# A change to a kernel

A Trainium2 kernel in raw Bass. Each change is traced through the code before it is run; then its result is given, and at the end why.

## The inputs

The reference program's inputs, by name, type and shape:

~~~text
x: float32 [4096, 128]
adj: float32 [4096, 4096]
L0_gnn_W1: float32 [64, 128]
L0_gnn_W2: float32 [64, 64]
L0_gnn_W3: float32 [64, 128]
L0_gnn_U1: float32 [2, 128, 128]
L0_gnn_U2: float32 [2, 128, 128]
L0_gnn_ln_g: float32 [128]
L0_gnn_ln_b: float32 [128]
~~~

## The kernel

This version passes the check below. Parts that the changes do not touch are left out, as marked.

~~~python
import math
from contextlib import ExitStack
import concourse.bass as bass
from concourse import mybir
FP32 = mybir.dt.float32
FP32R = mybir.dt.float32r
BF16 = mybir.dt.bfloat16
INT32 = mybir.dt.int32
ALU = mybir.AluOpType
ACT = mybir.ActivationFunctionType
AX = mybir.AxisListType
def gnn_kernel(
# ... lines 13 to 25 left out
):
    N, D = x.shape
    DA = w1.shape[0]
    STEPS = u1T.shape[1]
    P = 128
    T = N // P
    BI = adjT.shape[3]
    NB = N // BI
    TB = BI // P
    JT = N // P
    UNIT = 1024
    NU = N // UNIT
    UB = TB * NU
    MU = JT // 2
# ... lines 40 to 45 left out
    RING = 4
    JQ = JT // 8
    PARTS = JT // JQ
# ... lines 49 to 70 left out
    with ctx:
# ... lines 72 to 75 left out
        def sem(name):
            return ctx.enter_context(nc.semaphore(name))
# ... lines 78 to 83 left out
        xn = sb("xn", [P, T, D])
# ... lines 85 to 87 left out
        xaT = sb("xaT", [D, N])
        kA = sb("kA", [P, N], FP32R)
        kB = sb("kB", [DA + 2, N], FP32R)
        mq = sb("mq", [P, 2, 2, BI], FP32R)
        qA, qB = mq[:, 0, 0, :], mq[:, 0, 1, :]
        adj_in = sb("adj_in", [P, RING, JQ, BI])
# ... lines 94 to 99 left out
        t1 = sb("t1", [P, TB, D])
        t2 = sb("t2", [P, TB, D])
        wq = sb("wq", [D, P])
        wk = sb("wk", [D, P])
        w1_sb = sb("w1_sb", [DA, D])
        w2T_sb = sb("w2T_sb", [DA, DA])
        u_sb = sb("u_sb", [D, 2, STEPS, D])
        gain = sb("gain", [P, D])
        shift = sb("shift", [P, D])
        ident = sb("ident", [P, P])
        ones = sb("ones", [P, P])
        before = sb("before", [P, P])
# ... lines 112 to 206 left out
        rowexp = adj_in[:].rearrange("p (h r) a b -> p h (r a b)", h=2)
        first_exp = xa[:].rearrange("p t d -> p (t d)")
        natural = adj_in[:].rearrange("p (h r) a b -> p h (r a b)", h=2)
        flowT = z[:].rearrange("p t d -> p (t d)")
        NAT = N // 4
        NAT_LAG = 6
        ZT = TB // 2
        rest_in = ebuf[:, 0:N // UNIT, :].rearrange("p a b -> p (a b)").rearrange("p (k c e) -> p c k e", k=8, c=N // CHUNK)
        spare = xf[:].rearrange("p (a t) d -> p a (t d)", a=N // UNIT)
# ... lines 216 to 221 left out
        rest = ebuf[:, 0:N // UNIT, :].rearrange("p a b -> p (a b)")
        psL = [pb(f"psL{b}", [P, UNIT]) for b in range(3)]
        psO = pb("psO", [P, BI])
        psT = pb("psT", [P, TB, D])
        psQ = psT[:].rearrange("p t d -> p (t d)")
        psS = psQ
# ... lines 228 to 233 stand in the diff
        chain_p = sem("chain_p")
        w_ps, w_sb = sem("w_ps"), sem("w_sb")
        chain_v = sem("chain_v")
        stats_v = sem("stats_v")
# ... lines 238 to 245 stand in the diff
            names += ["listed", "cut_out", "counted"]
            names += ["h_gid", "h_x", "h_ref", "h_xt", "h_xts", "h_q", "h_qhi", "h_qlo",
# ... lines 248 to 250 left out
            if s == 0:
                names += ["h_l", "h_exp", "h_done", "m_l_ps", "m_exp_done"]
                names += ["r_n_ps", "r_n_sb", "m_n_ps", "m_y_sb", "m_yt_ps", "m_yt_sb", "xa_out"]
                names += ["sum_act", "sum_dve", "xf_scaled"]
            else:
# ... lines 256 to 268 stand in the diff
            return 1 if k == units - 1 and units % 3 == 1 else k % 3
        def user_before(k, units):
            before = [b for b in range(-units, k) if buffer(b % units, units) == buffer(k, units)]
            return before[-1]
# ... lines 273 to 283 stand in the diff
            end = flow_window(a)[1]
            fitting = [unit for unit in range(end + 1, NB * UB) if 4 <= unit % UB <= 8]
            return fitting[0] if fitting else None
# ... lines 287 to 292 stand in the diff
                for u in range(MU):
# ... lines 294 to 308 left out
        def features(s):
            return xn if s == 0 else xa
        def flows(s):
# ... lines 312 to 319 stand in the diff
            sp.wait_ge(ready, 1)
            for s in range(STEPS):
                sp.dma_start(list_dram[s].rearrange("(p t) c -> p (t c)", p=P), fresh[:]).then_inc(wiped, 16)
            for s in range(STEPS):
                g = S[s]
                def rank_store(i):
# ... lines 326 to 328 left out
                    with nc.allow_non_contiguous_dma(reason="cuts go out in row order"):
                        sp.dma_start(cut_dram[s][bass.ds(i * BI, BI), :].rearrange("(t p) o -> p (t o)", p=P),
# ... lines 331 to 334 left out
                        for dst, src in ((norm_dram, norm), (top_dram, top_exp)):
                            sp.dma_start(dst[s].rearrange("(p t) o -> p (t o)", p=P)[:, rows],
                                         src[:, rows]).then_inc(over, 16)
                def rank_loads(i, first, ended):
                    for r in range(PARTS):
                        if r == 1 and ended is not None:
                            rank_store(ended)
                        if not (first and r < RING):
                            sp.wait_ge(g["adj_used"], i * PARTS + r - RING + 1)
                        elif s > 0:
                            sp.wait_ge(S[0]["sum_act"], 2 * (T - 1 + r // 2))
                            sp.wait_ge(S[0]["sum_dve"], 2 * (T - 1 + r // 2))
                        sp.dma_start(adj_in[:, r % RING], adjT[i, :, r * JQ:(r + 1) * JQ, :]).then_inc(g["adj_in"][r % RING], 16)
                def flow_load(n):
                    if n >= RING:
                        sp.wait_ge(g["adj_used"], n - RING + 1)
                    sp.dma_start(adj_in[:, n % RING], adjT[n // PARTS, :, bass.ds(n % PARTS * JQ, JQ), :]).then_inc(g["adj_in"][n % RING], 16)
                if s == 0:
# ... lines 353 to 361 left out
                    for dst in (ref_dram, top_dram[1]):
                        sp.dma_start(dst.rearrange("(p t) o -> p (t o)", p=P), ones[:, 0:T]).then_inc(S[1]["cut_late"], 16)
# ... lines 364 to 372 left out
                def mix_loads(i, first):
# ... lines 374 to 376 left out
                    sp.dma_start(cutA[DA:DA + 1, :], rows).then_inc(g["cut_in"], 16)
                    sp.dma_start(cutA[DA + 1:DA + 2, :], rows).then_inc(g["cut_in"], 16)
                    sp.dma_start(cutB[DA + 1:DA + 2, :], rows).then_inc(g["cut_in"], 16)
                if s == 0:
# ... lines 381 to 394 left out
                    sp.wait_ge(g["adj_used"], NB * PARTS)
# ... lines 396 to 403 left out
                else:
# ... lines 405 to 415 left out
                    def result_store(r, i):
                        sp.wait_ge(g["res_sb"], r * NB + i + 1)
                        sp.dma_start(out[i * BI:(i + 1) * BI, :].rearrange("(t p) d -> p t d", p=P),
                                     t1[:]).then_inc(stored, 16)
# ... lines 420 to 430 left out
        def _(pool):
            n = 0
            def link(ins):
                nonlocal n
                n += 1
                ins.then_inc(pool_c, 1)
                pool.wait_ge(pool_c, n)
# ... lines 438 to 455 left out
            link(nc.gpsimd.iota(sign[DA:DA + 2, :], pattern=[[0, 1]], base=1, channel_multiplier=-2,
                                allow_small_or_imprecise_dtypes=True))
            link(nc.gpsimd.memset(power[:], -0.5))
            pool.sem_inc(ready, 1)
# ... lines 460 to 469 stand in the diff
                        last = nc.gpsimd.tensor_tensor(square, square, ident[:], ALU.add)
                        last.then_inc(g["self_in"], 1)
                def add_x(i, h):
                    pool.wait_ge(g["r_zo_sb"], 2 * i + h + 1)
                    pool.sem_inc(met, 1)
                    rows = slice(i * TB + h * ZT, i * TB + (h + 1) * ZT)
                    nc.gpsimd.tensor_tensor(t2[:, 0:ZT, :], t2[:, 0:ZT, :], xn[:, rows, :], ALU.add).then_inc(g["r_zx_sb"], 1)
# ... lines 477 to 515 left out
                else:
                    add_self(0)
                    pool.wait_ge(S[s - 1]["xa_out"], 16 * NB)
# ... lines 519 to 578 left out
                else:
# ... lines 580 to 601 left out
                    def add_rows(r, i):
                        pool.wait_ge(g["centred"], r * NB + i + 1)
                        pool.sem_inc(met, 1)
                        chained(nc.gpsimd.tensor_tensor(t1[:], t1[:], gain[:].unsqueeze(1).to_broadcast([P, TB, D]), ALU.mult))
                        chained(nc.gpsimd.tensor_tensor(t1[:], t1[:], shift[:].unsqueeze(1).to_broadcast([P, TB, D]), ALU.add))
# ... lines 607 to 613 stand in the diff
                    with pool.Fori(0, sweeps) as r:
                        pool.sem_clear(chain_p)
# ... lines 616 to 628 left out
        def _(pe):
            pe.wait_ge(loaded_first, 16 * LOADS_FIRST)
            nc.tensor.matmul(psQ[:, 0:DA], w1_sb[:], w2T_sb[:], start=True, stop=True).then_inc(w_ps, 1)
            pe.wait_ge(w_sb, 1)
            pe.wait_ge(ready, 2)
# ... lines 634 to 648 stand in the diff
                        c = (i * TB + t) * P
                        last = nc.tensor.transpose(psT[:, t, :], flowT[:, c:c + P], ident[:])
                    last.then_inc(g["r_n_ps"], 1)
                def z_terms(i, h):
# ... lines 653 to 655 left out
                    for e in range(ZT):
# ... lines 657 to 660 left out
                        last = nc.tensor.matmul(psT[:, 2 * e + 1, :], xaT[:, c:c + P], u_sb[:, 1, 0, :], start=True, stop=True)
# ... lines 662 to 672 left out
                def rank_q(i):
                    nc.tensor.matmul(psQ, wq[:], xaT[:, cols(i)], start=True, stop=True).then_inc(g["r_q_ps"], 1)
# ... lines 675 to 681 stand in the diff
                                            start=(j == 0), stop=(j == JT - 1))
                    if j % JQ == JQ - 1:
                        last.then_inc(g["adj_used"], 1)
                def rank_block(i, prev, more, turn):
                    def adj_with(k):
# ... lines 687 to 694 stand in the diff
                            pe.wait_ge(g["r_q_lo2"], i + 1)
                        for u in range(NU):
                            k = t * NU + u
                            if k == UB - 2 and more:
                                if prev is not None:
                                    pe.wait_ge(g["st_tally"], prev + 1)
# ... lines 701 to 706 stand in the diff
                                nc.tensor.matmul(o, qA[:, t * P:(t + 1) * P], kA[:, c:c + BI], start=True, stop=False)
                                last = nc.tensor.matmul(o, qB[0:DA + 2, t * P:(t + 1) * P], kB[0:DA + 2, c:c + BI],
                                                        start=False, stop=True)
                            last.then_inc(g["r_l_ps"], 1)
                            if prev is not None:
                                if k == slot(2, UB):
                                    pe.wait_ge(g["r_q_lo2"], i + 1)
                                if s == 0 and i * UB + k in ROWS_AT:
                                    to_rows(ROWS_AT[i * UB + k])
                                if s > 0 and k == slot(3, UB):
                                    z_terms(prev, 0)
                                if s > 0 and k == slot(8, UB):
                                    z_terms(prev, 1)
                                if k == slot(12, UB):
# ... lines 721 to 723 left out
                                    else:
                                        pe.wait_ge(g["r_z_sb"], 2 * prev + 2)
# ... lines 726 to 731 stand in the diff
                                    adj_part(a, j)
                            else:
                                if k == 1:
# ... lines 735 to 740 stand in the diff
                def tile_rows(r, c):
                    pe.wait_ge(g["h_x"], r * (PT * 16) + (c + 1) * 16)
                    nc.tensor.transpose(psT[:, 0, :], xgs[:, tile_slot(c), :], ident[:]).then_inc(g["h_xt"], 1)
                def tile_q(r, c):
                    pe.wait_ge(g["h_xts"], r * PT + c + 1)
                    nc.tensor.matmul(psQ[:, 0:P], wq[:], xgT[:], start=True, stop=True).then_inc(g["h_q"], 1)
                def tile_logits(r, c, n, bank):
                    if n == 0:
                        pe.wait_ge(g["h_qlo"], r * PT + c + 1)
                    for hb in range(2):
                        cc = (n * 2 + hb) * BI
                        o = psL[bank][:, hb * BI:(hb + 1) * BI]
                        nc.tensor.matmul(o, hqA, kA[:, cc:cc + BI], start=True, stop=False)
                        last = nc.tensor.matmul(o, hqB[0:DA + 2, :], kB[0:DA + 2, cc:cc + BI], start=False, stop=True)
                    last.then_inc(g["slot_full"], 1)
                def ranks(i):
# ... lines 757 to 766 stand in the diff
                    for j in range(0, RING * JQ // 2):
                        adj_part(FLOWS, j)
# ... lines 769 to 778 left out
                if s == 0:
                    to_rows(FLOWS - 1)
                    for j in range(RING * JQ // 2, RING * JQ):
                        adj_part(FLOWS, j)
# ... lines 783 to 786 left out
                if s == 0:
                    tiles = pe.value_load(count[0:1, 0:1], min_val=1, max_val=T)
                    def prepare_q(n):
# ... lines 790 to 792 left out
                        nc.tensor.matmul(psQ[:, 0:P], wq[:], oT[:, 0:P], start=True, stop=True).then_inc(g["h_q"], 1)
# ... lines 794 to 804 left out
                    pe.wait_ge(g["r_n_sb"], FLOWS)
# ... lines 806 to 823 left out
                    def mix_q(i):
                        nc.tensor.matmul(psQ, wq[:], xaT[:, cols(i)], start=True, stop=True).then_inc(g["m_q_ps"], 1)
                    def mix_block(i, prev, more):
                        def logits(u):
                            if not (prev is None and user_before(u, MU) < 0):
                                pe.wait_ge(g["m_exp_done"], i * MU + user_before(u, MU) + 1)
                            for hb in range(2):
                                j = 2 * u + hb
                                o = psL[buffer(u, MU)][:, hb * BI:(hb + 1) * BI]
                                nc.tensor.matmul(o, kA[:, j * P:(j + 1) * P], mqA(i), start=True, stop=False)
                                last = nc.tensor.matmul(o, kB[:, j * P:(j + 1) * P], mqB(i, slice(0, DA + 2)),
# ... lines 835 to 837 left out
                        for u in range(MU):
                            logits(u)
                            if u >= LAG:
                                if u == LAG and prev is not None:
                                    pe.wait_ge(g["m_o_sb"], i)
                                weigh(i, u - LAG)
                            elif prev is not None:
                                weigh(prev, MU - LAG + u)
                            if prev is not None:
                                if u == slot(3, MU):
# ... lines 848 to 857 stand in the diff
                            j = 2 * u + hb
                            last = nc.tensor.matmul(psO[:], xs[:, j, :], ekept[:, u % 2, hb * BI:(hb + 1) * BI],
                                                    start=(j == 0), stop=(j == JT - 1))
                        last.then_inc(g["mixed"], 1)
                    LAG = 2
                    mix_q(0)
                    mix_block(0, None, True)
# ... lines 865 to 873 stand in the diff
                    sweeps = pe.value_load(count[0:1, 0:1], min_val=1, max_val=SWEEPS)
# ... lines 875 to 879 left out
                    def mix_q(r, i):
                        nc.tensor.matmul(psQ, wq[:], xaT[:, cols(i)], start=True, stop=True).then_inc(g["m_q_ps"], 1)
                    def mix_logits(r, i, u):
                        w = SLOT["mix", i * MU + u]
                        slot_free(r, w)
                        for hb in range(2):
                            j = 2 * u + hb
                            o = psL[w % 3][:, hb * BI:(hb + 1) * BI]
                            nc.tensor.matmul(o, kA[:, j * P:(j + 1) * P], mqA(i), start=True, stop=False)
                            last = nc.tensor.matmul(o, kB[:, j * P:(j + 1) * P], mqB(i, slice(0, DA + 2)),
# ... lines 890 to 941 left out
                    with pe.Fori(0, sweeps) as r:
                        pe.wait_ge(g["h_qlo"], r * PT + 2)
                        pe.wait_ge(g["h_read"], r * PT + 1)
                        mix_q(r, 0)
# ... lines 946 to 958 left out
        def _(act):
            act.wait_ge(w_ps, 1)
            nc.scalar.copy(wq[:, 0:DA], psQ[:, 0:DA])
            nc.scalar.copy(wq[:, DA:P], psQ[:, 0:DA]).then_inc(w_sb, 1)
# ... lines 963 to 973 stand in the diff
                def rank_o_copy(i):
                    act.wait_ge(g["adj_used"], i * PARTS + PARTS)
                    nc.scalar.copy(flowT[:, i * BI:(i + 1) * BI] if s == 0 else oT[:], psO[:]).then_inc(g["r_o_sb"], 1)
                def rows_copy(i):
                    act.wait_ge(g["r_n_ps"], i + 1)
                    nc.scalar.copy(xf[:, i * TB:(i + 1) * TB, :], psT[:]).then_inc(g["r_n_sb"], 1)
                def other_copy(i, h):
# ... lines 981 to 983 left out
                    nc.scalar.copy(t2[:, 0:ZT, :], z_pair[:, :, 1, :]).then_inc(g["r_zo_sb"], 1)
                def mix_o_copy(i):
                    act.wait_ge(g["mixed"], i * MU + MU)
                    nc.scalar.copy(oT[:], psO[:]).then_inc(g["m_o_sb"], 1)
                def xaT_copy(i):
                    act.wait_ge(g["m_yt_ps"], i + 1)
                    nc.scalar.copy(xaT[:, cols(i)], psQ).then_inc(g["m_yt_sb"], 1)
                def add_rows(i, n):
                    t, q = n // 4, n % 4
                    if q % 2 == 0:
                        act.wait_ge(g["nat_in"][t % 2], i * (TB * 8) + 16 * (t // 2 + 1))
                        piece = natural[:, t % 2, q * NAT:(q + 1) * NAT]
                        nc.scalar.activation(piece, piece, ACT.Copy,
                                             accum_out=rowsum[:, bass.ds(i * TB + t, 1), q]).then_inc(g["sum_act"], 1)
# ... lines 998 to 1005 left out
                def rank_block(i, prev, more, turn):
                    for t in range(TB):
                        for u in range(NU):
                            k = t * NU + u
                            if prev is not None and k == slot(4, UB):
                                stats_prob(prev)
                            act.wait_ge(g["umax"], i * UB + k + 1)
                            ps = psL[(turn + k) % 3]
                            nc.scalar.activation(ps[:], ps[:], ACT.Exp, bias=umax[:, bass.ds(i * UB + k, 1)],
                                                 scale=1.0, accum_out=usum[:, bass.ds(i * UB + k, 1)]).then_inc(g["r_exp_done"], 1)
                            if k == UB - 4 and more:
                                q_hi(g["r_q_ps"], g["r_q_hi"], i + 1, 0, TB - 1)
                            if s > 0 and k == UB - 2:
                                rank_o_copy(i)
                            if s == 0 and i * UB + k in OVER_AT:
                                rank_o_copy(OVER_AT[i * UB + k])
                            if k == UB - 1 and more:
                                q_hi(g["r_q_ps"], g["r_q_hi2"], i + 1, TB - 1, TB)
                            if s == 0 and i * UB + k - 1 in ROWS_AT:
                                rows_copy(ROWS_AT[i * UB + k - 1])
                            if prev is not None:
                                if s > 0 and k in (slot(3, UB), slot(8, UB)):
                                    other_copy(prev, 0 if k == slot(3, UB) else 1)
                                if k == slot(10, UB):
                                    stats_half(prev)
                def tile_rows_copy(r, c):
                    act.wait_ge(g["h_xt"], r * PT + c + 1)
                    nc.scalar.copy(xgT[:], psT[:, 0, :]).then_inc(g["h_xts"], 1)
                def tile_q_hi(r, c):
                    act.wait_ge(g["h_q"], r * PT + c + 1)
                    nc.scalar.copy(hqA, psQ[:, 0:P]).then_inc(g["h_qhi"], 1)
                def tile_exp(r, c, n, bank, ready_at):
                    if n == 0:
                        act.wait_ge(g["h_ref"], r * (PT * 32) + (c + 1) * 32)
                    act.wait_ge(g["slot_full"], ready_at)
                    st = tile_slot(c)
# ... lines 1042 to 1052 stand in the diff
                    for n in range(2):
                        tile_exp(0, 0, n, n % 3, n + 1)
# ... lines 1055 to 1059 left out
                if s == 0:
                    rows_copy(FLOWS - 1)
# ... lines 1062 to 1065 left out
                if s == 0:
                    tiles = act.value_load(count[0:1, 0:1], min_val=1, max_val=T)
                    def prepare_q(n):
                        act.wait_ge(g["h_xt"], n + 1)
                        nc.scalar.copy(oT[:, 0:P], psT[:, 0, :]).then_inc(g["h_xts"], 1)
                        act.wait_ge(g["h_q"], n + 1)
                        nc.scalar.copy(qA[:, 0:P], psQ[:, 0:P]).then_inc(g["h_qhi"], 1)
# ... lines 1073 to 1093 left out
                    def mix_block(i, prev, more):
                        for u in range(MU):
                            act.wait_ge(g["m_l_ps"], i * MU + u + 1)
                            if not (prev is None and u < 2):
                                act.wait_ge(g["masked"], i * MU + u - 1)
                            nc.scalar.activation(eraw[:, u % 2, :], psL[buffer(u, MU)][:], ACT.Exp).then_inc(g["m_exp_done"], 1)
                            if prev is not None and u == 1:
                                mix_o_copy(prev)
                            if prev is not None and u == slot(5, MU):
                                xaT_copy(prev)
                            if u >= NAT_LAG:
                                add_rows(i, u - NAT_LAG)
                            elif prev is not None:
# ... lines 1107 to 1112 stand in the diff
                    mix_q_hi(0)
                    mix_block(0, None, True)
# ... lines 1115 to 1124 stand in the diff
                        st = tile_slot(c)
                        act.wait_ge(g["h_mid"], r * PT + c + 1)
# ... lines 1127 to 1130 left out
                    def mix_exp(r, n):
# ... lines 1132 to 1135 left out
                        nc.scalar.activation(raw_unit(n), psL[w % 3][:], ACT.Exp).then_inc(g["slot_read"], 1)
                    def mix_o_copy(r, i):
                        act.wait_ge(g["mixed"], r * (NB * MU) + (i + 1) * MU)
                        nc.scalar.copy(oT[:], psO[:]).then_inc(g["m_o_sb"], 1)
                    def mix_q_hi(r, i):
                        act.wait_ge(g["m_q_ps"], r * NB + i + 1)
                        nc.scalar.copy(mqA(i), psQ).then_inc(g["m_q_hi"], 1)
                    def centre(r, i, ln):
                        act.wait_ge(g["rstd_sb"], r * (NB * 2) + i * 2 + ln + 1)
                        if ln == 0:
                            act.wait_ge(stored, r * (NB * 16) + i * 16 + 16)
                        for t in range(TB):
                            last = nc.scalar.activation(t1[:, t, :], (yn if ln == 0 else t1)[:, t, :], ACT.Identity,
                                                        bias=offset[:, t:t + 1], scale=rstd[:, t:t + 1])
                        last.then_inc(g["centred"] if ln == 0 else g["res_sb"], 1)
                    def sweep_block(r, i):
                        p, c = i // 2, i // 2 + 2
                        ahead = i % 2 == 0 and p < PAIRS - 2
                        for u in range(MU):
                            mix_exp(r, i * MU + u)
                            if u == 10 and i > 0:
                                centre(r, i - 1, 0)
                            if u == 15 and i > 0:
                                centre(r, i - 1, 1)
# ... lines 1160 to 1177 left out
                    with act.Fori(0, sweeps) as r:
                        mix_q_hi(r, 0)
# ... lines 1180 to 1192 stand in the diff
            sorting = [0]
# ... lines 1194 to 1197 left out
            def link(ins):
                linked[0] += 1
                ins.then_inc(chain_v, 1)
                dve.wait_ge(chain_v, linked[0])
            def arrived(sem_, value):
                dve.wait_ge(sem_, value)
                dve.sem_inc(chain_v, 1)
                linked[0] += 1
# ... lines 1206 to 1212 left out
            v.memset(t1[:], 1.0)
# ... lines 1214 to 1216 left out
            link(v.tensor_copy(kB[DA:DA + 2, :].rearrange("p (b c) -> p b c", c=BI),
                               t1[DA:DA + 2, :, :].rearrange("p t d -> p (t d)").unsqueeze(1).to_broadcast([2, NB, BI])))
            for s in range(STEPS):
                g = S[s]
                top, rel, prob, cum, keep = sorted_views(s)
                restart, TOP = restarts[s], TOPS[s]
                SORTS = 2 * TOP // 8
# ... lines 1224 to 1234 stand in the diff
                    dve.wait_ge(hi, i + 1)
                    c = slice(first * P, last * P)
                    v.tensor_tensor(qB[0:DA, c], psQ[0:DA, c], qA[0:DA, c].bitcast(FP32), ALU.subtract).then_inc(lo, 1)
# ... lines 1238 to 1251 left out
                def rel_step(i, n):
                    if n == 0:
                        return v.tensor_copy(mx[:], top[:, :, 0])
                    if n == 1:
                        return v.tensor_tensor(rel[:], top[:], bc(mx[:], TOP), ALU.subtract)
# ... lines 1257 to 1364 left out
                def tile_q_lo(r, c):
                    dve.wait_ge(g["h_qhi"], r * PT + c + 1)
                    v.tensor_tensor(hqB[0:DA, :], psQ[0:DA, 0:P], hqA[0:DA, :].bitcast(FP32), ALU.subtract).then_inc(g["h_qlo"], 1)
                def sort_over():
                    dve.wait_ge(sorted_v, sorting[0])
                def rank_block(i, prev, more, turn):
# ... lines 1371 to 1375 left out
                    for t in range(TB):
                        for u in range(NU):
# ... lines 1378 to 1385 left out
                            for c in range(CU):
# ... lines 1387 to 1398 left out
                                if prev is not None:
# ... lines 1400 to 1403 left out
                            if s > 0 and prev is not None and k in (slot(5, UB), slot(10, UB)):
                                z_rows(prev, 0 if k == slot(5, UB) else 1)
                            if u == NU - 1:
                                sort_over()
                                if t == 0 and prev is not None:
# ... lines 1409 to 1411 left out
                            if prev is not None and k == UB - 3:
# ... lines 1413 to 1416 left out
                            if k == UB - 3 and more:
# ... lines 1418 to 1430 stand in the diff
                    sort_step(TB - 1, n)
# ... lines 1432 to 1449 left out
                if s == 0:
                    tiles = dve.value_load(count[0:1, 0:1], min_val=1, max_val=T)
                    def prepare(n):
                        dve.wait_ge(g["h_qhi"], n + 1)
                        v.tensor_tensor(qB[0:DA, 0:P], psQ[0:DA, 0:P], qA[0:DA, 0:P].bitcast(FP32), ALU.subtract).then_inc(g["h_qlo"], 1)
# ... lines 1455 to 1591 left out
                    def add_rows(i, n):
                        t, q = n // 4, n % 4
                        if q % 2 == 1:
                            dve.wait_ge(g["nat_in"][t % 2], i * (TB * 8) + 16 * (t // 2 + 1))
                            v.tensor_reduce(rowsum[:, bass.ds(i * TB + t, 1), q], natural[:, t % 2, q * NAT:(q + 1) * NAT],
                                            AX.X, ALU.add).then_inc(g["sum_dve"], 1)
                    def scale_rows(i):
                        tiles_ = bass.ds(i * TB, TB)
                        dve.wait_ge(g["sum_act"], i * (2 * TB) + 2 * TB)
                        arrived(g["sum_dve"], i * (2 * TB) + 2 * TB)
# ... lines 1602 to 1604 left out
                        v.tensor_tensor(xf[:, tiles_, :], xf[:, tiles_, :], bc(rinv[:, tiles_], D), ALU.mult).then_inc(g["xf_scaled"], 1)
                    def mix_block(i, prev, more):
                        fresh_chain()
                        for u in range(MU):
                            dve.wait_ge(g["m_exp_done"], i * MU + u + 1)
                            if not (prev is None and u < 2):
# ... lines 1611 to 1613 left out
                            if prev is not None:
                                if u == slot(4, MU):
                                    attend_y(prev)
                                if u == NAT_LAG + 1:
                                    scale_rows(prev)
                            if u >= NAT_LAG:
                                add_rows(i, u - NAT_LAG)
                            elif prev is not None:
# ... lines 1622 to 1627 stand in the diff
                    mix_block(0, None, True)
# ... lines 1629 to 1637 stand in the diff
                    largest = top_sb[:, 0:NEXT]
                    factor = [math.exp(SPAN / 2 ** k) for k in range(FINE + 1)]
                    def tile_begin(r, c, exps_at):
                        st = tile_slot(c)
                        arrived(g["slot_read"], exps_at)
# ... lines 1643 to 1765 left out
                    def cut_rows(r, i):
# ... lines 1767 to 1770 left out
                        link(v.scalar_tensor_tensor(out=mqB(i, slice(DA, DA + 2)), in0=cuth[DA:DA + 2, :].bitcast(FP32), scalar=sign[DA:DA + 2, :],
                                                    in1=cutB[DA:DA + 2, :], op0=ALU.mult, op1=ALU.add))
# ... lines 1773 to 1780 left out
                    def spread(rows):
                        for t in range(TB):
                            last = v.bn_stats(parts[:, t, :], rows[:, t, :])
                        link(last)
                        for t in range(TB):
                            last = v.bn_aggr(moments[:, t, :], parts[:, t, :])
                        link(last)
                        v.tensor_scalar(nmean[:], moments[:, :, 0], -1.0, None, ALU.mult)
                        v.tensor_scalar(var[:], moments[:, :, 1], LN_EPS, None, ALU.add).then_inc(g["var_sb"], 1)
                    def z_add(r, i):
                        arrived(g["m_z_ps"], r * NB + i + 1)
                        link(v.tensor_tensor(t2[:], psT[:], bc(norm[:, i * TB:(i + 1) * TB], D), ALU.mult))
# ... lines 1793 to 1800 stand in the diff
                        if n == 8:
# ... lines 1802 to 1849 left out
                    link(v.memset(cutB[DA:DA + 1, :], 0.0))
# ... lines 1851 to 1861 left out
                    with dve.Fori(0, sweeps) as r:
# ... lines 1863 to 1865 left out
                        for i in range(NB):
# ... lines 1867 to 1874 stand in the diff
    import numpy as np
# ... lines 1876 to 1878 left out
    arrays = {
        "x": x,
        "xT": x.T,
        "adj": adj,
        "adjT": adj.reshape(n // BI, BI, n // 128, 128).transpose(0, 3, 2, 1),
        "w1": L0_gnn_W1,
        "w2T": L0_gnn_W2.T,
        "w3T": L0_gnn_W3.T,
# ... lines 1887 to 1901 left out
~~~

## The check

Each version is built for the chip and then run in the instruction-level simulator with its race detector on. The run must end, and the outputs must be finite and agree with the reference within bounds. A version can fail by a data race, a semaphore race, a deadlock, NaN or inf, wrong values, a read of memory that it has not written, or a refusal by the build. The simulator fills memory that was never written with NaN and refuses most reads of bytes that still belong to an earlier tile.

## Change 1, to the kernel above

~~~diff
--- before.py
+++ after.py
@@ -228,6 +228,7 @@
         z_pair = psT[:].rearrange("p (e w) d -> p e w d", w=2)
         loaded = sem("loaded")
         loaded_first = sem("loaded_first")
+        xt_in = [sem(f"xt_in{u}") for u in range(NU)]
         ready = sem("ready")
         pool_c = sem("pool_c")
         met = sem("met")
@@ -238,8 +239,11 @@
         sorted_v = sem("sorted_v")
         wiped = sem("wiped")
         stored = sem("stored")
+        adj_arrived = [sem(f"adj_in_{k}") for k in range(RING)]
+        def adj_loads(s, i, r):
+            return ((s * NB + i) * (PARTS // RING) + r // RING + 1) * 16
         def step_sems(s):
-            names = ["k_ps", "k_act", "k_dve"]
+            names = ["k_ps", "k_act", "k_dve", "k_pool"]
             names += ["r_q_ps", "r_q_hi", "r_q_lo", "r_q_hi2", "r_q_lo2", "r_l_ps", "r_exp_done", "r_o_sb"]
             names += ["umax", "adj_used", "self_in"]
             names += ["st_rel", "st_prob", "st_half", "st_ehalf", "st_hard", "st_cut", "st_before", "st_tally", "st_place"]
@@ -256,13 +260,13 @@
                 names += ["slot_full", "slot_read", "h_read", "cut_late"]
                 names += ["r_z_ps", "r_zo_sb", "r_zx_sb", "r_z_sb", "m_z_ps", "m_z_add", "var_sb", "rstd_sb", "centred", "normed", "res_sb"]
             signals = {name: sem(f"{name}{s}") for name in names}
-            signals["adj_in"] = [sem(f"adj_in{s}_{k}") for k in range(RING)]
+            signals["adj_in"] = adj_arrived
             if s == 0:
                 signals["nat_in"] = [sem(f"nat_in_{k}") for k in range(2)]
             return signals
         S = [step_sems(s) for s in range(STEPS)]
         block = ctx.enter_context(nc.Block())
-        LOADS_FIRST, LOADS = 5, 5
+        LOADS_FIRST, LOADS = 4, 5
         def cols(i, w=BI):
             return bass.ds(i * w, w)
         def buffer(k, units):
@@ -273,11 +277,15 @@
         def slot(k, units):
             return k * units // 16
         FLOWS = 6
+        FLOW_FROM = 3
         def flow_window(a):
-            return a * NB * UB // FLOWS, (a + 1) * NB * UB // FLOWS
+            units = NB * UB - FLOW_FROM
+            return FLOW_FROM + a * units // FLOWS, FLOW_FROM + (a + 1) * units // FLOWS
         def flow_parts(unit):
             a = next(b for b in range(FLOWS) if unit < flow_window(b)[1])
             first, end = flow_window(a)
+            if unit < first:
+                return a, range(0)
             before = max(unit - first - 1, 0) * JT // (end - first - 1)
             return a, range(before, max(unit - first, 0) * JT // (end - first - 1))
         def flow_rows(a):
@@ -287,6 +295,8 @@
         ROWS_AT = {flow_rows(a): a for a in range(FLOWS) if flow_rows(a) is not None}
         OVER_AT = {flow_window(a)[1] - 1: a for a in range(FLOWS)}
         assert len(ROWS_AT) == FLOWS - 1 and len(set(unit // UB for unit in ROWS_AT)) == FLOWS - 1
+        def k_bank(u):
+            return (0, 2, 1, 0)[u]
         def sweep_slots():
             order = []
             for i in range(NB):
@@ -312,8 +322,11 @@
             return xn if s == 0 else xf
         @block.sync
         def _(sp):
-            for dst, src in ((w1_sb[:], w1), (w2T_sb[:], w2T), (wk[:, 0:DA], w3T), (wk[:, DA:P], w3T), (xaT[:], xT)):
+            for dst, src in ((w1_sb[:], w1), (w2T_sb[:], w2T), (wk[:, 0:DA], w3T), (wk[:, DA:P], w3T)):
                 sp.dma_start(dst, src).then_inc(loaded_first, 16)
+            for u in range(NU):
+                sp.dma_start(xaT[:, u * UNIT:(u + 1) * UNIT], xT[:, u * UNIT:(u + 1) * UNIT]).then_inc(xt_in[u], 16)
+            sp.wait_ge(xt_in[1], 16)
             for dst, src in ((xn[:], x.rearrange("(t p) d -> p t d", p=P)), (u_sb[:, 0], u1T),
                              (u_sb[:, 1], u2T), (gain[:], ln_g), (shift[:], ln_b)):
                 sp.dma_start(dst, src).then_inc(loaded, 16)
@@ -460,10 +473,14 @@
             for s in range(STEPS):
                 g = S[s]
                 source = x if s == 0 else xa_dram
+                for u in range(NU):
+                    c = slice(u * UNIT, (u + 1) * UNIT)
+                    pool.wait_ge(g["k_act"], u + 1)
+                    nc.gpsimd.tensor_copy(kB[0:DA, c], kA[0:DA, c]).then_inc(g["k_pool"], 1)
                 if s == 0:
                     pool.wait_ge(wiped, 16 * STEPS)
                 def add_self(i):
-                    pool.wait_ge(g["adj_in"][i % RING], (i * (PARTS // RING) + i // RING) * 16 + 16)
+                    pool.wait_ge(g["adj_in"][i % RING], adj_loads(s, i, i))
                     pool.sem_inc(met, 1)
                     for t in range(TB):
                         square = adj_in[:, i % RING, t, t * P:(t + 1) * P]
@@ -607,7 +624,8 @@
                         nc.gpsimd.tensor_tensor(t1[:], t1[:], xn[:, i * TB:(i + 1) * TB, :], ALU.add).then_inc(g["normed"], 1)
                     def scaled(r, i):
                         spread_of(r, i, 0)
-                        add_rows(r, i)
+                        if i < NB - 1:
+                            add_rows(r, i)
                         spread_of(r, i, 1)
                     gather_tile(0, 1)
                     tile_store(0, 0)
@@ -634,15 +652,21 @@
             for s in range(STEPS):
                 g = S[s]
                 xs, fs = features(s), flows(s)
-                if s > 0:
-                    pe.wait_ge(S[s - 1]["m_yt_sb"], NB)
-                for u in range(NU):
-                    if u >= 3:
-                        pe.wait_ge(g["k_dve"], u - 2)
+                def k_unit(of, u):
                     for hb in range(2):
-                        last = nc.tensor.matmul(psL[u % 3][:, hb * BI:(hb + 1) * BI], wk[:],
+                        last = nc.tensor.matmul(psL[k_bank(u)][:, hb * BI:(hb + 1) * BI], wk[:],
                                                 xaT[:, (2 * u + hb) * BI:(2 * u + hb + 1) * BI], start=True, stop=True)
-                    last.then_inc(g["k_ps"], 1)
+                    last.then_inc(of["k_ps"], 1)
+                def first_q(of):
+                    nc.tensor.matmul(psQ, wq[:], xaT[:, cols(0)], start=True, stop=True).then_inc(of["r_q_ps"], 1)
+                if s == 0:
+                    for u in range(NU):
+                        pe.wait_ge(xt_in[u], 16)
+                        if u == NU - 1:
+                            pe.wait_ge(g["k_dve"], 1)
+                        k_unit(g, u)
+                        if u == 0:
+                            first_q(g)
                 def to_rows(i):
                     pe.wait_ge(g["r_o_sb"], i + 1)
                     for t in range(TB):
@@ -675,7 +699,7 @@
                 def adj_part(i, j):
                     r = j // JQ
                     if j % JQ == 0:
-                        pe.wait_ge(g["adj_in"][r % RING], (i * (PARTS // RING) + r // RING) * 16 + 16)
+                        pe.wait_ge(g["adj_in"][r % RING], adj_loads(s, i, r))
                         if r == i:
                             pe.wait_ge(g["self_in"], (i + 1) * TB)
                     last = nc.tensor.matmul(psO[:], fs[:, j, :], adj_in[:, r % RING, j % JQ, :],
@@ -687,8 +711,6 @@
                         counts = (0,) + (2,) * 8 + (3, 3) + (2,) * 5
                         assert len(counts) == UB and sum(counts) == JT
                         return range(sum(counts[:k]), sum(counts[:k + 1]))
-                    if prev is None:
-                        pe.wait_ge(loaded, 16 * LOADS)
                     pe.wait_ge(g["r_q_lo"], i + 1)
                     for t in range(TB):
                         if t == TB - 1:
@@ -701,6 +723,9 @@
                                 rank_q(i + 1)
                             if not (prev is None and k < 3):
                                 pe.wait_ge(g["r_exp_done"], i * UB + k - 2)
+                            if prev is None and k < NU:
+                                pe.wait_ge(g["k_dve"], NU - 1 if k < 2 else NU)
+                                pe.wait_ge(g["k_pool"], max(k + 1, NU - 1) if k < 2 else NU)
                             for hb in range(2):
                                 c = (u * 2 + hb) * BI
                                 o = psL[(turn + k) % 3][:, hb * BI:(hb + 1) * BI]
@@ -726,6 +751,8 @@
                                     ranks(prev)
                             if s == 0:
                                 a, flow = flow_parts(i * UB + k)
+                                if i * UB + k == FLOW_FROM:
+                                    pe.wait_ge(loaded, 16 * LOADS)
                                 if a > 0 and i * UB + k == flow_window(a)[0] + 1:
                                     pe.wait_ge(g["r_o_sb"], a)
                                 for j in flow:
@@ -735,6 +762,8 @@
                                     if prev is not None:
                                         pe.wait_ge(g["r_o_sb"], i)
                                     else:
+                                        pe.wait_ge(S[0]["m_yt_sb"], NB)
+                                        k_unit(g, NU - 1)
                                         pe.wait_ge(S[0]["xf_scaled"], NB)
                                 for j in adj_with(k):
                                     adj_part(i, j)
@@ -757,10 +786,8 @@
                     pe.wait_ge(g["st_hard"], i + 1)
                     nc.tensor.matmul(psS[:, 0:TB], before[:], hard[:], start=True, stop=True)
                     nc.tensor.matmul(psS[:, TB:2 * TB], ones[:], hard[:], start=True, stop=True).then_inc(g["st_before"], 1)
-                rank_q(0)
-                pe.wait_ge(g["k_dve"], NU)
                 for i in range(NB):
-                    rank_block(i, i - 1 if i > 0 else None, i < NB - 1, i % 3)
+                    rank_block(i, i - 1 if i > 0 else None, i < NB - 1, (i + 1) % 3)
                 pe.wait_ge(g["st_tally"], NB - 1)
                 if s == 0:
                     pe.wait_ge(g["r_o_sb"], FLOWS)
@@ -848,10 +875,13 @@
                                     mix_to_rows(prev)
                                 if u == slot(5, MU):
                                     mix_back(prev)
-                            if u == slot(10, MU) and more:
+                            if u == slot(10, MU):
                                 if prev is not None:
                                     pe.wait_ge(g["m_yt_sb"], prev + 1)
-                                mix_q(i + 1)
+                                if more:
+                                    mix_q(i + 1)
+                                else:
+                                    first_q(S[s + 1])
                     def weigh(i, u):
                         pe.wait_ge(g["masked"], i * MU + u + 1)
                         for hb in range(2):
@@ -865,9 +895,14 @@
                     with pe.Fori(1, NB - 1) as i:
                         mix_block(i, i - 1, True)
                     mix_block(NB - 1, NB - 2, False)
-                    for u in range(MU - LAG, MU):
-                        weigh(NB - 1, u)
-                    pe.wait_ge(g["m_yt_sb"], NB - 1)
+                    k_unit(S[s + 1], 0)
+                    weigh(NB - 1, MU - 2)
+                    pe.wait_ge(g["m_exp_done"], NB * MU)
+                    k_unit(S[s + 1], 1)
+                    k_unit(S[s + 1], 2)
+                    weigh(NB - 1, MU - 1)
+                    assert LAG == 2
+                    pe.wait_ge(S[s + 1]["r_q_lo2"], 1)
                     mix_to_rows(NB - 1)
                     mix_back(NB - 1)
                 else:
@@ -963,11 +998,9 @@
             for s in range(STEPS):
                 g = S[s]
                 top, rel, prob, cum, keep = sorted_views(s)
-                for u in range(NU):
-                    c = slice(u * UNIT, (u + 1) * UNIT)
-                    act.wait_ge(g["k_ps"], u + 1)
-                    nc.scalar.copy(kA[:, c], psL[u % 3][:])
-                    nc.scalar.copy(kB[0:DA, c], psL[u % 3][0:DA, :]).then_inc(g["k_act"], 1)
+                def k_hi(of, u):
+                    act.wait_ge(of["k_ps"], u + 1)
+                    nc.scalar.copy(kA[:, u * UNIT:(u + 1) * UNIT], psL[k_bank(u)][:]).then_inc(of["k_act"], 1)
                 def q_hi(ps, sb_, i, first=0, last=TB):
                     act.wait_ge(ps, i + 1)
                     nc.scalar.copy(qA[:, first * P:last * P], psQ[:, first * P:last * P]).then_inc(sb_, 1)
@@ -1042,11 +1075,16 @@
                     nc.scalar.activation(rowexp[:, st, n * UNIT:(n + 1) * UNIT], psL[bank][:], ACT.Exp,
                                          bias=hrefs[:, st:st + 1], scale=1.0,
                                          accum_out=hsum[:, st, n:n + 1]).then_inc(g["slot_read"], 1)
-                q_hi(g["r_q_ps"], g["r_q_hi"], 0, 0, TB - 1)
-                act.wait_ge(g["r_q_lo"], 1)
-                q_hi(g["r_q_ps"], g["r_q_hi2"], 0, TB - 1, TB)
+                def first_q_hi(of):
+                    q_hi(of["r_q_ps"], of["r_q_hi2"], 0, TB - 1, TB)
+                    q_hi(of["r_q_ps"], of["r_q_hi"], 0, 0, TB - 1)
+                if s == 0:
+                    for u in range(NU):
+                        k_hi(g, u)
+                        if u == 0:
+                            first_q_hi(g)
                 for i in range(NB):
-                    rank_block(i, i - 1 if i > 0 else None, i < NB - 1, i % 3)
+                    rank_block(i, i - 1 if i > 0 else None, i < NB - 1, (i + 1) % 3)
                 if s > 0:
                     tile_rows_copy(0, 0)
                     tile_q_hi(0, 0)
@@ -1107,6 +1145,8 @@
                                 add_rows(prev, u - NAT_LAG + MU)
                             if more and u == slot(11, MU):
                                 mix_q_hi(i + 1)
+                            if not more and u == slot(11, MU):
+                                first_q_hi(S[s + 1])
                     def mix_q_hi(i):
                         act.wait_ge(g["m_q_ps"], i + 1)
                         nc.scalar.copy(mqA(i), psQ).then_inc(g["m_q_hi"], 1)
@@ -1115,10 +1155,14 @@
                     with act.Fori(1, NB - 1) as i:
                         mix_block(i, i - 1, True)
                     mix_block(NB - 1, NB - 2, False)
+                    for u in range(NU - 1):
+                        k_hi(S[s + 1], u)
                     mix_o_copy(NB - 1)
                     xaT_copy(NB - 1)
                     for n in range(MU - NAT_LAG, MU):
                         add_rows(NB - 1, n)
+                        if n == MU - NAT_LAG + 2:
+                            k_hi(S[s + 1], NU - 1)
                 else:
                     sweeps = act.value_load(count[0:1, 0:1], min_val=1, max_val=SWEEPS)
                     def tile_cut(r, c):
@@ -1180,13 +1224,13 @@
                         for i in range(NB):
                             sweep_block(r, i)
                         mix_o_copy(r, NB - 1)
-                        centre(r, NB - 1, 0)
-                        centre(r, NB - 1, 1)
                         tile_rows_copy(r, PT + 1)
                         tile_q_hi(r, PT + 1)
+                        centre(r, NB - 1, 0)
                         for n in range(NU):
                             w = SLOT["tile", PAIRS - 2, n]
                             tile_exp(r, PT + 1, n, w % 3, r * SW + AHEAD + w + 1)
+                        centre(r, NB - 1, 1)
         @block.vector
         def _(dve):
             linked = [0]
@@ -1224,11 +1268,16 @@
                 WIDE = WIDES[s]
                 WU = UNIT // WIDE
                 W8 = NU * WU * 8
-                for u in range(NU):
+                def k_lo(of, u):
                     c = slice(u * UNIT, (u + 1) * UNIT)
-                    dve.wait_ge(g["k_act"], u + 1)
-                    v.tensor_tensor(kA[DA:P, c], psL[u % 3][DA:P, :], kA[DA:P, c].bitcast(FP32),
-                                    ALU.subtract).then_inc(g["k_dve"], 1)
+                    dve.wait_ge(of["k_act"], u + 1)
+                    v.tensor_tensor(kA[DA:P, c], psL[k_bank(u)][DA:P, :], kA[DA:P, c].bitcast(FP32),
+                                    ALU.subtract).then_inc(of["k_dve"], 1)
+                def first_q_lo(of):
+                    link(v.memset(qB[DA:DA + 2, :].bitcast(FP32), 0.0))
+                    dve.wait_ge(of["r_q_hi2"], 1)
+                    q_lo(of["r_q_hi"], of["r_q_lo"], 0, 0, TB - 1)
+                    q_lo(of["r_q_hi"], of["r_q_lo2"], 0, TB - 1, TB)
                 def bc(ap, n):
                     return ap.unsqueeze(2).to_broadcast([P, TB, n])
                 def q_lo(hi, lo, i, first, last):
@@ -1418,13 +1467,15 @@
                                 q_lo(g["r_q_hi"], g["r_q_lo"], i + 1, 0, TB - 1)
                             if k == 0 and prev is not None:
                                 q_lo(g["r_q_hi2"], g["r_q_lo2"], i, TB - 1, TB)
-                link(v.memset(qB[DA:DA + 2, :].bitcast(FP32), 0.0))
-                if s > 0:
+                if s == 0:
+                    for u in range(NU):
+                        k_lo(g, u)
+                        if u == 0:
+                            first_q_lo(g)
+                else:
                     link(v.memset(hqB[DA:DA + 2, :].bitcast(FP32), 0.0))
-                q_lo(g["r_q_hi"], g["r_q_lo"], 0, 0, TB - 1)
-                q_lo(g["r_q_hi2"], g["r_q_lo2"], 0, TB - 1, TB)
                 for i in range(NB):
-                    rank_block(i, i - 1 if i > 0 else None, i < NB - 1, i % 3)
+                    rank_block(i, i - 1 if i > 0 else None, i < NB - 1, (i + 1) % 3)
                 for n in range(SORTS):
                     if s > 0 and n == SORTS - 4:
                         tile_q_lo(0, 0)
@@ -1622,6 +1673,8 @@
                                 add_rows(prev, u - NAT_LAG + MU)
                             if more and u == slot(12, MU):
                                 mix_q_lo(i + 1)
+                            if not more and u == slot(12, MU):
+                                first_q_lo(S[s + 1])
                     link(v.memset(cutB[DA:DA + 1, :], 0.0))
                     dve.wait_ge(g["norm_in"], 16)
                     mix_q_lo(0)
@@ -1629,9 +1682,13 @@
                     with dve.Fori(1, NB - 1) as i:
                         mix_block(i, i - 1, True)
                     mix_block(NB - 1, NB - 2, False)
+                    k_lo(S[s + 1], 0)
+                    k_lo(S[s + 1], 1)
                     attend_y(NB - 1)
+                    k_lo(S[s + 1], 2)
                     for n in range(MU - NAT_LAG, MU):
                         add_rows(NB - 1, n)
+                    k_lo(S[s + 1], NU - 1)
                     scale_rows(NB - 1)
                 else:
                     weights = (rowexp[:, 0, :], rowexp[:, 1, :])
@@ -1793,8 +1850,13 @@
                         dve.sem_inc(g["m_z_add"], 1)
                         link(v.tensor_tensor(yn[:], t2[:], z[:, i * TB:(i + 1) * TB, :], ALU.add))
                     def normed_spread(r, i):
-                        arrived(g["normed"], r * NB + i + 1)
+                        arrived(g["normed"], r * (NB - 1) + i + 1)
                         spread(t1)
+                    def last_rows(r):
+                        arrived(g["centred"], r * NB + NB)
+                        link(v.tensor_tensor(t1[:], t1[:], gain[:].unsqueeze(1).to_broadcast([P, TB, D]), ALU.mult))
+                        link(v.tensor_tensor(t1[:], t1[:], shift[:].unsqueeze(1).to_broadcast([P, TB, D]), ALU.add))
+                        link(v.tensor_tensor(t1[:], t1[:], xn[:, (NB - 1) * TB:NB * TB, :], ALU.add))
                     def search_step(r, c, n):
                         if n < 2 * FIRST:
                             halve(c, 1 + n // 2, n % 2)
@@ -1867,8 +1929,9 @@
                             sweep_block(r, i)
                         z_add(r, NB - 1)
                         spread(yn)
-                        normed_spread(r, NB - 1)
                         tile_q_lo(r, PT + 1)
+                        last_rows(r)
+                        spread(t1)
                         tile_begin(r, PT + 1, r * SW + AHEAD + SLOT["tile", PAIRS - 2, NU - 1] + 1)
 BI = 512
 def kernel(x, adj, L0_gnn_W1, L0_gnn_W2, L0_gnn_W3, L0_gnn_U1, L0_gnn_U2, L0_gnn_ln_g, L0_gnn_ln_b):
~~~

### Trace

1. Hunks in order.
- New `xt_in` (NU semaphores), one `adj_arrived` ring for both steps, `adj_loads`, `k_pool`; `LOADS_FIRST` 5 to 4.
- `FLOW_FROM = 3` shifts the flow windows; `k_bank` = (0, 2, 1, 0).
- SP loads `xaT` in four pieces. Pool copies `kA[0:DA]` to `kB[0:DA]`. Pool skips `add_rows` for the last block.
- PE: `k_unit`, `first_q`; `turn` becomes `(i + 1) % 3`; new `k_dve`/`k_pool` waits; `loaded` waited at unit 3. Step 1's units 0 to 2 move into step 0's mix tail, unit 3 into its rank block 0.
- ACT and DVE: `k_hi`, `k_lo`, `first_q_hi`, `first_q_lo` with the same moves; the order at the sweep's end changes; `last_rows` on DVE.

Constants: four `k_bank` entries give NU=4, so N=4096, NB=8, TB=4, UB=16, JT=32, MU=16, JQ=4, PARTS=8, RING=4. `psL` fills 6 PSUM banks, `psO` 1, `psT`/`psQ` 1.

2. Shared ring. Step 0 makes 64 loads, 16 per ring slot, ending at 256. `adj_loads(1,0,0)` = (8*2+0+1)*16 = 272, the first load of step 1. At s=0 the formula equals the old one. Step 1's first loads wait for `sum_act` and `sum_dve`, after `adj_used` 64 in step 0, so no increment of step 1 can meet a step 0 wait. Closed.

3. Start. `w1`, `w2T` and both `wk` halves give 64 = 16*4. PE waits `xt_in[u]` before unit u; `first_q` reads columns 0:512, inside piece 0. `first_q` overwrites `psQ` after `w_sb`, incremented by the second ACT copy, so the old contents are read. SP waits only on its own DMA. No cycle.

4. Step 0 banks. Units 0, 1, 2, 3 use psL 0, 2, 1, 0. Unit 3 waits `k_dve` 1, and DVE waited `k_act` 1, so both readers are done. ACT runs `k_hi(0)`, both q copies, `k_hi(1)`; DVE runs `k_lo(0)`, the memset, both `q_lo`. DVE waits `r_q_hi`, which ACT raises after `r_q_hi2`, so the two do not read `psQ` together. PE never waits for q before unit 3.

5. First rank units: k=0 takes psL (1+0)%3 = 1, k=1 takes 2, k=2 takes 0. k=0 waits `k_dve` 3 and `k_pool` 3: unit 0 of `kA`/`kB` is ready and psL 1 (unit 2) is read. k=1 likewise frees psL 2. k=2 waits 4 and 4, freeing psL 0. UB%3 = 1, so block i starts at (i+1)%3; k=3 waits `r_exp_done` 1, the reader of psL 1. The last units 13, 14, 15 of block 7 sit in 0, 1, 2; earlier they sat in 2, 0, 1. Tile units 0 and 1 use banks 0 and 1, formerly freed by exps 127 and 128 and now by 126 and 127. Any sufficient old wait still suffices; those PE waits are left out.

6. Pool copy. Is `kA[0:DA]` written first, and is the copy legal? ACT increments `k_act` on the copy that writes it. Both operands are SBUF, both FP32R, partitions 0:DA; the Trainium skill (GPSIMD) lists `tensor_copy` and bars only PSUM. DVE concurrently writes `kA[DA:P]`, disjoint. The values are already rounded, so `kB` holds what ACT would write. Rows DA:DA+2 stay with DVE.

7. Flow windows. 125 units give starts 3, 23, 44, 65, 86, 107 and end 128. Window 0: unit 3 gives range(0,0), unit 4 starts j at 0, unit 22 reaches 19*32//19 = 32. Middle window 44 to 65: unit 64 gives 20*32//20 = 32. Last: unit 127 gives 32. Units 0 to 2 return `range(0)`. `xn` is first read at unit 4, after `loaded` 80 at unit 3. Rows units: 24, 52, 68, 87, 116, in blocks 1, 3, 4, 5, 7: five distinct, and the assertion holds. The old ones were 22, 52, 68, 86, 116, the same blocks. Unit 24 is k=8 and ACT copies at k=9, inside the allowed span.

8. Early `first_q` in mix block 7. PE at u=10 waits `m_yt_sb` 7, so `psQ` is read, then writes q of block 0. ACT at u=11 writes `qA`. Could PE still read it? `mq` has two halves and `mix_q_hi(i + 1)` is written while block i is in use; with i%2 indexing, block 7 uses half 1 and `qA` belongs to half 0, last read by block 6. The definition of `mqA` is left out. DVE's memset at u=12 follows `m_exp_done` 125, hence all block 6 logits. `link` orders the memset before `q_lo`.

9. Mix tail banks. `buffer` gives u=12 bank 0, u=13 bank 1, u=14 bank 2, u=15 bank 1. Logits 15 waited for exp 13, so exp 12 is done and `k_unit` 0 may take bank 0. Then `m_exp_done` 128 frees banks 2 and 1 for units 1 and 2. They read xaT columns below 3072, blocks 0 to 5, against `m_yt_sb` 7. ACT overwrites `kA` only after `k_ps` of step 1, behind every mix logit; the Trainium skill (TensorE) states that matmuls complete in program order. Pool's `kB` write follows `k_act`.

10. psT in the tail. `mix_to_rows(7)` overwrites `psQ`; it waits `r_q_lo2` 1, the last q reader. The removed `m_yt_sb` 7 wait was made at u=10. Closed.

11. Does unit 3 form a cycle? PE: k=0, k=1 logits (`k_dve` 3, `k_pool` 3), then `m_yt_sb` 8, `k_unit` 3, then `xf_scaled` 8. ACT: `k_hi` 0 to 2, o copy, xaT copy, rows 10 to 12, `k_hi(3)`, rest. DVE: `k_lo` 0, 1, attend, `k_lo` 2, rows, `k_lo` 3, `scale_rows`. Everything PE waits on before `k_unit` 3 precedes ACT's wait for `k_ps` 4. `xf_scaled` is waited after `k_unit` 3. Pool's `add_self(0)` follows its unit 3 copy, and PE needs `self_in` only after `k_unit` 3. Bank 0 is free through `k_dve` 3. No cycle, provided Pool's step 0 end waits on nothing later; part is left out.

12. Sweep end. ACT: o copy, tile rows, tile q, centre 0, tile exps, centre 1. DVE: `z_add`, spread, `tile_q_lo`, `last_rows`, spread. `h_qhi` comes before centre 0, and `centred` before `last_rows`. Centre 1 needs the second `rstd_sb`, from Pool after the second `var_sb`; DVE supplies it without tile exps. `h_xt` requires tile PT+1 gathered; a gather after `scaled(r, 7)` on Pool would be delayed, but `scaled` would block on its second `var_sb`, behind DVE's `tile_q_lo`, closing a cycle. Pool's order there is left out, so this stays a small doubt.

13. `last_rows`. `normed` now rises 7 per sweep; waits use r*(NB-1)+i+1, and block 6 of sweep 0 expects 7. `centred` r*8+8 counts all blocks. Three linked DVE operations write `t1` before `spread` reads it. Rewriting `nmean` and `var` follows `centred`, which follows `rstd_sb`, so Pool has read the old ones. `gain`, `shift`, `xn` were loaded before PE's unit 3 wait, which orders all of this.

14. Weighing. Semaphores grow by net 2 (4 + 2 + 4 - 8); the total cannot be formed. The riskiest new access is step 1's k units in psL and `kA` during the mix tail; `pe.wait_ge(g["m_exp_done"], NB * MU)` and the `k_ps` waits close it. Left are the unseen Pool order at the sweep end, Pool's left-out end of step 0 and the `mqA` indexing. The forecast is a pass.

Verdict before the run: it passes the check (chance of passing: 77 in 100).

### Result

The version passed the check. It also gave the right result on a Trainium2 chip.

## Why change 1 passed

A near version failed with a data race:

~~~text
PsumBankConflict: PSUM bank conflict (core 0): DVE READ(psT) and the earlier Activation READ(psT) both use PSUM bank 7, partitions 0-31, and nothing orders them: the earlier instruction is Activation instruction #5 and engine DVE is only synchronized with Activation instructions through #4.
Prior Instruction I-6189 : ACT TensorCopy wait:S[r_q_ps0]>=1 out=[dt.float32r@mq_set+384:[[2048, 128], [1, 128]]] in=[dt.float32@psT_set+384:[[512, 128], [1, 128]]]  update:S[r_q_hi20]++1
[cut]
~~~

From that version to this one:

~~~diff
--- before.py
+++ after.py
@@ -725,7 +725,4 @@
                                 pe.wait_ge(g["r_exp_done"], i * UB + k - 2)
                             if prev is None and k < NU:
-                                if s > 0 and k == 2:
-                                    pe.wait_ge(S[s - 1]["m_yt_sb"], NB)
-                                    k_unit(g, NU - 1)
                                 pe.wait_ge(g["k_dve"], NU - 1 if k < 2 else NU)
                                 pe.wait_ge(g["k_pool"], max(k + 1, NU - 1) if k < 2 else NU)
@@ -766,4 +763,6 @@
                                         pe.wait_ge(g["r_o_sb"], i)
                                     else:
+                                        pe.wait_ge(S[0]["m_yt_sb"], NB)
+                                        k_unit(g, NU - 1)
                                         pe.wait_ge(S[0]["xf_scaled"], NB)
                                 for j in adj_with(k):
@@ -1078,6 +1077,6 @@
                                          accum_out=hsum[:, st, n:n + 1]).then_inc(g["slot_read"], 1)
                 def first_q_hi(of):
+                    q_hi(of["r_q_ps"], of["r_q_hi2"], 0, TB - 1, TB)
                     q_hi(of["r_q_ps"], of["r_q_hi"], 0, 0, TB - 1)
-                    q_hi(of["r_q_ps"], of["r_q_hi2"], 0, TB - 1, TB)
                 if s == 0:
                     for u in range(NU):
@@ -1277,6 +1276,7 @@
                 def first_q_lo(of):
                     link(v.memset(qB[DA:DA + 2, :].bitcast(FP32), 0.0))
+                    dve.wait_ge(of["r_q_hi2"], 1)
                     q_lo(of["r_q_hi"], of["r_q_lo"], 0, 0, TB - 1)
-                    q_lo(of["r_q_hi2"], of["r_q_lo2"], 0, TB - 1, TB)
+                    q_lo(of["r_q_hi"], of["r_q_lo2"], 0, TB - 1, TB)
                 def bc(ap, n):
                     return ap.unsqueeze(2).to_broadcast([P, TB, n])
~~~

The easiest place to break was `psQ` in `first_q_hi` and `first_q_lo`. ACT and DVE both read the q product there, and `psQ` is one PSUM bank. The old code kept them apart with `act.wait_ge(g["r_q_lo"], 1)` between the two ACT copies; this change removes it.

In the near version ACT copied columns 0:384 and raised `r_q_hi`. It then copied the last 128 columns, while `r_q_hi` alone already let DVE subtract. The message names that ACT copy: `psT_set+384`, updating `r_q_hi20`, Activation instruction #5 with DVE synchronized through #4. The DVE instruction is not printed; likely it is the first `q_lo`.

Now ACT copies the last tile first, and `dve.wait_ge(of["r_q_hi2"], 1)` plus the `r_q_hi` wait in `q_lo` put both ACT reads before either DVE read. The rule is in the message and on the skill's PSUM page: two engines may not use one bank and quadrant unordered, even with both reading disjoint columns.

The near version also waited `xf_scaled` at k=1 before `k_unit(g, NU - 1)` at k=2, while DVE runs `k_lo(S[s + 1], NU - 1)` before `scale_rows(NB - 1)`. That looks like a cycle (not run); here `k_unit` stands before that wait.

The trace in hindsight. The forecast was right. Step 4 examined the deciding pair, and step 11 the `xf_scaled` cycle. Step 4 is thin: it closes on "ACT raises after r_q_hi2" and does not quote `dve.wait_ge(of["r_q_hi2"], 1)`. Step 14 ranked the psL and `kA` reuse as riskiest and left out `psQ`, where the near version failed. Step 8 rested on the left-out `mqA`, step 12 on Pool's left-out order at the sweep end, and step 11 on Pool's left-out end of step 0. The pass settles these three for the simulator, and the correct chip result agrees with it.

To carry over. When a change removes a wait between two ScalarE reads of a PSUM bank that VectorE also reads, check that each ScalarE read and each VectorE read of it are still ordered, for example by VectorE waiting for both reads before its first, even where the columns differ. When a producer is moved into a later block, check that it is issued before any wait whose signal depends on its consumers.
